# A change to a kernel

A Trainium2 kernel in raw Bass. Each change is traced through the code before it is run; then its result is given, and at the end why.

## The inputs

From the reference program:

~~~python
kernel_name = 'mk_seq_postln_d2_jaxref_r8_107ed4'
~~~

The reference program's inputs, by name, type and shape:

~~~text
L0_attn_x: float32 [16, 256, 128]
L0_attn_W_qkv: float32 [128, 384]
L0_attn_b_qkv: float32 [384]
L0_attn_W_proj: float32 [128, 128]
L0_attn_b_proj: float32 [128]
L0_ffn_q_nw: float32 [255, 128]
L0_ffn_q_nb: float32 [255]
L0_ffn_q_w1: float32 [256, 128, 16]
L0_ffn_q_b1: float32 [256, 16]
L0_ffn_q_w2: float32 [256, 16, 128]
L0_ffn_q_b2: float32 [256, 128]
L0_ffn_k_nw: float32 [255, 128]
L0_ffn_k_nb: float32 [255]
L0_ffn_k_w1: float32 [256, 128, 16]
L0_ffn_k_b1: float32 [256, 16]
L0_ffn_k_w2: float32 [256, 16, 128]
L0_ffn_k_b2: float32 [256, 128]
L0_ffn_v_nw: float32 [255, 128]
L0_ffn_v_nb: float32 [255]
L0_ffn_v_w1: float32 [256, 128, 16]
L0_ffn_v_b1: float32 [256, 16]
L0_ffn_v_w2: float32 [256, 16, 128]
L0_ffn_v_b2: float32 [256, 128]
L0_ffn_f_nw: float32 [255, 128]
L0_ffn_f_nb: float32 [255]
L0_ffn_f_w1: float32 [256, 128, 16]
L0_ffn_f_b1: float32 [256, 16]
L0_ffn_f_w2: float32 [256, 16, 128]
L0_ffn_f_b2: float32 [256, 128]
L1_attn_Wg: float32 [128, 128]
L1_attn_bg: float32 [128]
L1_attn_Wv: float32 [128, 128]
L1_attn_bv: float32 [128]
L1_attn_Wd: float32 [128, 128]
L1_attn_bd: float32 [128]
L1_ffn_Wqkv: float32 [6, 128, 3072]
L1_ffn_q_scale: float32 [6, 64]
L1_ffn_k_scale: float32 [6, 64]
L1_ffn_Wo: float32 [6, 1024, 128]
L1_ffn_ln_g: float32 [6, 128]
L1_ffn_ln_b: float32 [6, 128]
L1_ffn_W1: float32 [6, 128, 682]
L1_ffn_b1: float32 [6, 682]
L1_ffn_W2: float32 [6, 341, 128]
L1_ffn_b2: float32 [6, 128]
~~~

## The kernel

This version passes the check below. Parts that the changes do not touch are left out, as marked.

~~~python
from contextlib import ExitStack
import numpy as np
import concourse.bass as bass
from concourse import mybir
F32 = mybir.dt.float32
BF16 = mybir.dt.bfloat16
F32R = mybir.dt.float32r
U32 = mybir.dt.uint32
I32 = mybir.dt.int32
ALU = mybir.AluOpType
ACT = mybir.ActivationFunctionType
AX_X = mybir.AxisListType.X
SEQS = 16
T = 256
# ... lines 15 to 17 left out
def clear_semaphores(nc, semaphores):
    semaphores = list(semaphores.values())
    with nc.Block() as block:
        @block.gpsimd
        def _(pool):
            for semaphore in semaphores[0::4]:
                pool.sem_clear(semaphore)
        @block.vector
        def _(dve):
            for semaphore in semaphores[1::4]:
                dve.sem_clear(semaphore)
        @block.scalar
        def _(act):
            for semaphore in semaphores[2::4]:
                act.sem_clear(semaphore)
        @block.sync
        def _(sp):
            for semaphore in semaphores[3::4]:
                sp.sem_clear(semaphore)
# ... lines 37 to 46 left out
def causal_attention(nc, dram, X, rows_dram, ident):
    with ExitStack() as ctx:
# ... lines 49 to 88 left out
        banks = [ctx.enter_context(nc.psum_tensor(f"a_bank{i}", [128, 512], F32)) for i in range(8)]
# ... lines 90 to 92 left out
        s = {n: ctx.enter_context(nc.semaphore("a_" + n)) for n in names}
        ctx.callback(clear_semaphores, nc, s)
        def wait(eng, name, seq, per=1, part=None):
            if isinstance(seq, int) and not 0 <= seq < SEQS:
                return
            eng.wait_ge(s[name], seq * per + (per if part is None else part))
# ... lines 99 to 116 left out
        def _(sp):
# ... lines 118 to 124 left out
            for rows in rows_dram:
                for part in range(4):
                    sp.dma_start(rows.rearrange("(q p n) c -> q p (n c)", q=4, p=128)[part], zeros[:]).then_inc(s["rows_cleared"], 16)
            sp.wait_ge(s["rows_cleared"], 16 * 4 * len(rows_dram))
        @block.tensor
        def _(pe):
# ... lines 131 to 155 left out
            def score_banks(pair, mask, left, right, rows, j, left_late, right_late, par, done):
# ... lines 157 to 164 left out
                for n, g in enumerate(gs):
                    for job, i in pair:
                        at = slice(64 * (i % 2), 64 * (i % 2) + rows)
                        mm = nc.tensor.matmul(banks[job % 4][:, width * n:width * n + width], left[at, par, 2 * g + i // 2, left_late],
                                              right[at, par, 2 * g + i // 2, right_late], start=False, stop=n == len(gs) - 1,
# ... lines 170 to 204 left out
            def attend(t, par, G):
# ... lines 206 to 213 left out
                bank, at = banks[6 + G // 2], 256 * (G % 2)
                for tile in range(2):
                    for i in range(4):
                        rhs = PTa[:, par, i, G, :] if tile == 0 else PTb[:, par, i, G, :]
                        mm = nc.tensor.matmul(bank[32 * i:32 * i + 32, at + 128 * tile:at + 256], V[:, par, tile, 4 * G + i, :], rhs,
                                              start=tile == 0, stop=tile == 1, skip_group_check=True)
                mm.then_inc(s["pv_done"], 1)
            def values_turned(t, gp):
# ... lines 222 to 224 left out
                for tile in range(2):
                    for g in range(2):
                        at = 256 * tile + 128 * g
                        mm = nc.tensor.transpose(banks[6 + gp][:, at:at + 128], raw[:, gp, 256 * g + 128 * tile:256 * g + 128 * tile + 128],
# ... lines 229 to 307 left out
        def _(act):
            act.wait_ge(s["bias_done"], 1)
            act.wait_ge(s["memset_done"], 5)
            def first_piece(k, job):
# ... lines 312 to 315 left out
                for g in range(2):
                    G = 2 * (job % 4) + g
# ... lines 318 to 420 left out
        def _(dve):
# ... lines 422 to 426 left out
            def rest_of(k, job):
# ... lines 428 to 434 left out
                for g in range(2):
                    G = 2 * (job % 4) + g
# ... lines 437 to 498 left out
            def take_maxima_off(p, was, half):
# ... lines 500 to 502 left out
                for t in range(2):
                    wait(dve, "mt_done", p, 4, 2 * half + t + 1)
                    part = qs[:, was, 4 * half:4 * half + 4, 128 * t:128 * t + 128]
                    nc.vector.tensor_tensor(part, part, banks[2 * half + t][:].rearrange("p (g t) -> p g t", g=4), ALU.add)\
# ... lines 507 to 546 left out
    wqk[..., :n, :] = w[:, 0:2]
    bias = np.zeros((2, A_GP, 2, 8, A_DH), np.float32)
    bias[..., :n, :] = b[0:2]
    bias = bias.reshape(2, A_GP, 2, 64)
    bias[1, :, :, A_ROWS:A_AUG] = 1.0
    out = {"A_Wqk": wqk.reshape(D, 2, A_GP, 128), "A_qk_bias": bias.reshape(2, A_GP, 128).transpose(2, 0, 1)}
    out["A_Wv"] = w[:, 2].reshape(D, D)
    out["A_v_bias"] = b[2].reshape(D)
    out["A_Wp"] = np.asarray(i["L0_attn_W_proj"])
    out["A_p_bias"] = np.asarray(i["L0_attn_b_proj"]).reshape(D, 1)
    return out
def constants_a():
    late = np.triu(np.ones((128, 128), bool), 1)
    q = np.zeros((128, 256), np.float32)
    q[:, 128:][late] = NEG
    k = np.zeros((128, 256), np.float32)
    k[:, :128][late.T] = NEG
    later = np.zeros((2, 8, A_DH, 2, 2), np.float32)
    for qk, pieces in enumerate((Q_PIECES, K_PIECES)):
        for block, piece in enumerate(pieces):
            later[:, block, :, qk, 0] = -1.0 if piece >= 2 else 0.0
            later[:, block, :, qk, 1] = -1.0 if piece == 3 else 0.0
    b = lambda a: a.astype(mybir.dt.np(BF16))
    eye = np.eye(128, dtype=np.float32)
    return {"A_later": later.reshape(128, 2, 2), "neg_ident": b(-eye), "ident_b": b(eye), "mask_q": b(q), "mask_k": b(k)}
DEPTH = 8
LEAVES = 2 ** DEPTH
LW = 16
NG = 8
GT = SEQS * T // NG
CHUNKS = 32
CHUNK_LEAVES = LEAVES // CHUNKS
SLOTS = 64
SG = 4
SGROUPS = SLOTS // SG
NT = SEQS * T // 128
PIECES = 3
BROWS = CHUNK_LEAVES * (PIECES + 1)
ROW = D + BROWS // 2
# ... lines 586 to 591 stand in the diff
BT = BATCH * T
BTILES = BT // 128
def standardise(nc, dram, X, XN, ident):
    with ExitStack() as ctx:
        def sb(name, shape, dt=F32):
            return ctx.enter_context(nc.sbuf_tensor("n_" + name, shape, dt))
        mean_w = sb("mean_w", [128, 128])
        var_w = sb("var_w", [128, 1])
        eps = sb("eps", [128, 1])
        xc = sb("xc", [128, 4, BT])
        xsq = sb("xsq", [128, 3, BT])
        sd = sb("sd", [128, 2, BTILES])
        root = sb("root", [128, 2, BTILES])
        inv = sb("inv", [128, 2, BTILES])
        ps = ctx.enter_context(nc.psum_tensor("n_ps", [128, 2, 512], F32))
        ps_var = ctx.enter_context(nc.psum_tensor("n_var", [128, 2, 512], F32))
        ps_inv = ctx.enter_context(nc.psum_tensor("n_spread", [128, 2, 512], F32))
        names = "memset_done mean_done xc_ready xsq_ready var_done sd_ready root_ready inv_ready spread_done xn_ready".split()
        s = {n: ctx.enter_context(nc.semaphore("n_" + n)) for n in names}
        ctx.callback(clear_semaphores, nc, s)
        block = ctx.enter_context(nc.Block())
        @block.tensor
        def _(pe):
            pe.wait_ge(s["memset_done"], 3)
            def mean(b):
                if b >= 2:
                    pe.wait_ge(s["xc_ready"], b - 1)
                nc.tensor.matmul(ps[:, b % 2, :], mean_w[:], X[:, BATCH * b:BATCH * b + BATCH, PAD:], start=True, stop=True)\
                    .then_inc(s["mean_done"], 1)
            def var(b):
                pe.wait_ge(s["xsq_ready"], b + 1)
                if b >= 2:
                    pe.wait_ge(s["sd_ready"], b - 1)
                for t in range(BTILES):
                    mm = nc.tensor.matmul(ps_var[:, b % 2, t:t + 1], xsq[:, b % 3, 128 * t:128 * t + 128], var_w[:],
                                          start=True, stop=True)
                mm.then_inc(s["var_done"], 1)
            def spread(b):
                pe.wait_ge(s["inv_ready"], b + 1)
# ... lines 631 to 686 left out
def routed_feed_forwards(nc, dram, src, modules, act_func, rows_dram, out_dram, scattered, gathered, bias_dram, table, pos, ident):
    with ExitStack() as ctx:
# ... lines 689 to 698 left out
        restart = sb("restart", [128, 16, NT])
# ... lines 700 to 712 left out
        place = spare[:, 1024:2048].rearrange("p (c t) -> p c t", t=NT)
# ... lines 714 to 716 left out
        oc_sets = sb("oc", [128, sets, CHUNKS, NT], BF16)
        mod8_sets = sb("mod8", [128, sets, NT, BROWS], BF16)
# ... lines 719 to 723 left out
        pos_f = sb("pos_f", [128, NT])
        pos_i = sb("pos_i", [128, NT], U32)
        pos_row = sb("pos_row", [128, NT], U32)
        pos_slot = sb("pos_slot", [128, NT], U32)
# ... lines 728 to 733 left out
        rows = sb("rows", [128, NT, ROW])
# ... lines 735 to 747 left out
        py = ctx.enter_context(nc.psum_tensor(f"{tag}_ps_y", [128, 512], F32))
# ... lines 749 to 752 left out
        s = {n: ctx.enter_context(nc.semaphore(f"{tag}_{n}")) for n in names}
# ... lines 754 to 771 left out
        def run(eng, step):
            for q in range(UNROLL):
                step(q, q)
            with eng.Fori(1, n_steps // UNROLL) as turn:
                for u in range(UNROLL):
                    step(turn * UNROLL + u, u)
            for q in range(n_steps, n_steps + 2):
                step(q, q % UNROLL)
        def live(q):
            return not isinstance(q, int) or 0 <= q < n_steps
        def field(packed, j):
            return (packed >> 6 * j) & 63
        @block.sync
        def _(sp):
            for dst, name in consts:
                sp.dma_start(dst[:], dram[name]).then_inc(s["consts_in"], 16)
            for m, (name, _, _) in enumerate(modules):
                sp.dma_start(nodes[:, m], dram[name + "_nw"]).then_inc(s["nodes_in"], 16)
                sp.dma_start(node_b[:, m], dram[name + "_nb"]).then_inc(s["nodes_in"], 16)
                sp.dma_start(table_base[:, m, :], dram["table_base"][modules[m][2]:modules[m][2] + 1, :]).then_inc(s["nodes_in"], 16)
            for m, (name, _, _) in enumerate(modules):
                sp.dma_start(bias_rows[:, m, :].rearrange("p (h n) -> p h n", h=2), dram[name + "_b"].rearrange("(h p) n -> p h n", h=2))\
                    .then_inc(s["bias_in"], 16)
            def load_weights(m):
                name, _, half = modules[m]
                quarter = CHUNKS // 4
                for part in range(4):
                    at = CHUNKS * half + quarter * part
                    sp.dma_start(table[:, at:at + quarter, :], dram[name + "_w"][:, quarter * part:quarter * part + quarter, :])\
                        .then_inc(s[f"w_in{m}"], 16)
            for m in range(n_mod):
                sp.dma_start(B[leaf_rows(m)[1], :, :], dram["leaf_mask"]).then_inc(s["mask_in"], 16)
            for m in range(n_mod):
                for piece in range(PIECES):
                    sp.wait_ge(s["bias_split"], 5 * m + 2 * piece + 1)
                    for h in range(2):
                        sp.dma_start(bias_dram[m][16 * h:16 * h + 16, CHUNK_LEAVES * piece:CHUNK_LEAVES * piece + CHUNK_LEAVES, :],
                                     bias_parts[:, m, piece, 256 * h:256 * h + 256]).then_inc(s["bias_out"], 16)
            sp.wait_ge(s["bias_out"], 16 * 2 * PIECES * n_mod)
            load_weights(0)
            for m in range(n_mod):
                sp.dma_start(B[leaf_rows(m)[0], :, :], bias_dram[m].rearrange("c r n -> r c n")).then_inc(s["b_in"], 16)
            if n_mod > 1:
                load_weights(1)
            def load(k):
                m, first = divmod(k, SGROUPS // 2)
                if k >= SRING:
                    sp.wait_ge(s["xt_done"], 2 * (k - SRING) + 2)
                if first == 0:
                    sp.wait_ge(scattered[m], 16 * NT)
                sp.dma_start(xrow[:, k % SRING], rows_dram[m][128 * WIDE * first:128 * WIDE * (first + 1)].rearrange("(p j) c -> p j c", j=WIDE))\
                    .then_inc(s[f"in{k % SRING}"], 16)
            def store(k):
                m, first = divmod(k, SGROUPS // 2)
                sp.wait_ge(s["y_ready"], 2 * k + 2)
                sp.dma_start(out_dram[m][128 * WIDE * first:128 * WIDE * (first + 1)].rearrange("(p j) c -> p j c", j=WIDE),
                             yrow[:, k % 2].rearrange("p (j c) -> p j c", j=WIDE)).then_inc(s[f"y_out{k % 2}"], 16)
                if first == SGROUPS // 2 - 1 and m + 2 < n_mod:
                    load_weights(m + 2)
            for k in range(n_steps // 2 + SRING + 1):
                if k < n_steps // 2:
                    load(k)
                if k >= SRING + 1:
                    store(k - SRING - 1)
        @block.tensor
        def _(pe):
            pe.wait_ge(s["nodes_in"], 48 * n_mod)
            def build_rows(k):
                if k >= 2:
                    pe.wait_ge(s["rows_ready"], k - 1)
                for t in range(4):
                    at = 512 * k + 128 * t
                    mm = nc.tensor.transpose(rows_bank(k)[:, 128 * t:128 * t + 128], src[:, at:at + 128], ident[:])
                mm.then_inc(s["rows_done"], 1)
            def route_bits(g, j):
                m = g // NG
                if g >= 2:
                    pe.wait_ge(s["onehot_ready"], 2 * g - 3 + j)
                nc.tensor.matmul(route_bank(g)[:, j, :], nodes[:, m, 128 * j:128 * j + 128], src[:, (g % NG) * GT:(g % NG + 1) * GT],
                                 start=True, stop=True).then_inc(s["bits_done"], 1)
            def match(g, j):
                if g == 0 and j == 0:
                    pe.wait_ge(s["consts_in"], 16 * len(consts))
                pe.wait_ge(s["bits_ready"], 2 * g + 2)
                for half in range(2):
                    mm = nc.tensor.matmul(route_bank(g)[:, j, :], paths[:, half, 128 * j:128 * j + 128], bits[:, g % 2, half, :],
                                          start=half == 0, stop=half == 1)
                mm.then_inc(s["match_done"], 1)
            def token_onehots(g):
                w = CHUNKS + BROWS
                pe.wait_ge(s["onehot_ready"], 2 * g + 2)
                if g >= 1:
# ... lines 864 to 869 left out
            def counts(m, h):
# ... lines 871 to 882 left out
                part = oc_sets[:, m % 2, 16 * h:16 * h + 16, :].rearrange("p c t -> p (c t)")
                nc.tensor.matmul(totals, ones_b[:], part, start=True, stop=True)
                nc.tensor.matmul(later, later_rows[:], part, start=True, stop=True).then_inc(s["cnt_done"], 1)
            def turn(q, u):
                r, at = u // 2 % SRING, SG * (u % 2)
# ... lines 888 to 892 left out
                for j in range(SG):
                    nc.tensor.transpose(px[:, 128 * j:128 * j + 128], xrow[:, r, at + j, 0:D], ident[:])
                for j in range(SG):
                    mm = nc.tensor.matmul(pl[0:BROWS, 128 * j:128 * j + 128], xrow[:, r, at + j, D:ROW].bitcast(BF16), ident_b[:],
# ... lines 897 to 914 left out
            def second(q, u, packed):
# ... lines 916 to 918 left out
                for j in range(SG):
                    cols = slice(128 * j, 128 * j + 128)
                    w = table[:, bass.ds(field(packed, j), 1), 128:256].rearrange("p o n -> p (o n)")
# ... lines 922 to 952 left out
            def step(q, u):
                packed = None
                if live(q - 2):
                    packed = pe.value_load(chunk_no[0:1, bass.ds(q - 2, 1)], min_val=0, max_val=64 ** SG - 1)
                if live(q):
                    turn(q, u)
# ... lines 959 to 964 left out
        def _(act):
            w = CHUNKS + BROWS
            def rows_taken(k):
                act.wait_ge(s["rows_done"], k + 1)
                nc.scalar.activation(rows[:, 4 * k:4 * k + 4, 0:D], rows_bank(k)[:].rearrange("p (t d) -> p t d", d=D), ACT.Copy)\
# ... lines 970 to 978 left out
            def token_onehots(g):
                m, at = divmod(g, NG)
                act.wait_ge(s["oc_done"], g + 1)
                if m >= 2 and at == 0:
# ... lines 983 to 985 left out
                nc.scalar.activation(oc_sets[:, m % 2, :, 4 * at:4 * at + 4].rearrange("p c t -> p t c"), tiles[:, :, 0:CHUNKS], ACT.Copy)\
                    .then_inc(s["oc_ready"], 1)
                nc.scalar.activation(mod8_sets[:, m % 2, 4 * at:4 * at + 4, :], tiles[:, :, CHUNKS:], ACT.Copy).then_inc(s["oc_ready"], 1)
# ... lines 989 to 1011 left out
                if g < n_groups + 1:
                    match(g - 1, 0)
                    match(g - 1, 1)
                if n_mod > 1 and 2 <= g < NG + 2:
                    rows_taken(g - 2)
            if n_mod == 1:
                for k in range(NG):
                    rows_taken(k)
            def step(q, u):
                if live(q):
                    turned(q, u)
                if live(q - 1):
                    hidden(q - 1, (u - 1) % UNROLL)
                if live(q - 2):
                    outputs(q - 2, (u - 2) % UNROLL)
            run(act, step)
        @block.gpsimd
        def _(pool):
            nc.gpsimd.memset(ones_b[:], 1.0).then_inc(s["memset_done"], 1)
            nc.gpsimd.memset(ones_c[:], 1.0).then_inc(s["memset_done"], 1)
            nc.gpsimd.memset(restart[:], 1.0).then_inc(s["restart_set"], 1)
            pool.wait_ge(s["restart_set"], 1)
            nc.gpsimd.memset(restart[:, :, 0:1], 0.0).then_inc(s["memset_done"], 1)
            nc.gpsimd.memset(zero_row[:], 0.0).then_inc(s["memset_done"], 1)
            pool.wait_ge(s["bias_in"], 16 * n_mod)
            for m in range(n_mod):
                source = bias_rows[:, m, :]
                rest = bias_rest[:, m, :]
                nc.gpsimd.tensor_copy(bias_parts[:, m, 0, :], source).then_inc(s["bias_split"], 1)
                pool.wait_ge(s["bias_split"], 5 * m + 1)
                nc.gpsimd.tensor_tensor(rest, source, bias_parts[:, m, 0, :], ALU.subtract).then_inc(s["bias_split"], 1)
                pool.wait_ge(s["bias_split"], 5 * m + 2)
                nc.gpsimd.tensor_copy(bias_parts[:, m, 1, :], rest).then_inc(s["bias_split"], 1)
                pool.wait_ge(s["bias_split"], 5 * m + 3)
                nc.gpsimd.tensor_tensor(rest, rest, bias_parts[:, m, 1, :], ALU.subtract).then_inc(s["bias_split"], 1)
                pool.wait_ge(s["bias_split"], 5 * m + 4)
                nc.gpsimd.tensor_copy(bias_parts[:, m, 2, :], rest).then_inc(s["bias_split"], 1)
            def scatter(m):
                pool.wait_ge(s["oc_ready"], 2 * NG * (m + 1))
                if m == 0:
                    pool.wait_ge(s["rows_ready"], NG)
                else:
                    pool.wait_ge(scattered[m - 1], 16 * NT)
                nc.gpsimd.tensor_copy(rows[:, :, D:ROW].bitcast(BF16), mod8_sets[:, m % 2]).then_inc(s["mod_ready"], 1)
# ... lines 1056 to 1061 stand in the diff
                if m == 0:
                    pool.wait_ge(s["chunk_ready"], 2 * n_mod)
# ... lines 1064 to 1069 stand in the diff
                scatter(m)
            for m in range(n_mod - 1):
                gather(m)
            for half in range(2):
                pool.wait_ge(s[f"y_out{half}"], 16 * SGROUPS // 4 * n_mod)
            for m in range(n_mod - 1):
                pool.wait_ge(gathered[m], 16 * NT)
        @block.vector
        def _(dve):
            dve.wait_ge(s["memset_done"], 4)
            dve.wait_ge(s["nodes_in"], 48 * n_mod)
            def route_bits(g, j):
                dve.wait_ge(s["bits_done"], 2 * g + j + 1)
                if g >= 2:
                    dve.wait_ge(s["match_done"], 2 * g - 2)
                nc.vector.scalar_tensor_tensor(bits[:, g % 2, j, :], route_bank(g)[:, j, :], node_b[:, g // NG, j:j + 1],
                                               zero_row[:].to_broadcast([128, GT]), ALU.add, ALU.is_gt).then_inc(s["bits_ready"], 1)
            def places(m, h):
                totals, later = count_banks(m, h)
                dve.wait_ge(s["cnt_done"], 2 * m + h + 1)
                half = slice(16 * h, 16 * h + 16)
                part = place[:, half, :].rearrange("p c t -> p (c t)")
                nc.vector.tensor_tensor_scan(part, restart[:].rearrange("p c t -> p (c t)"), totals, 0.0, ALU.mult, ALU.add)\
                    .then_inc(s["before_ready"], 1)
                dve.wait_ge(s["before_ready"], 2 * m + h + 1)
                nc.vector.tensor_scalar(tiles_i[:, half], place[:, half, NT - 1], 127.0, None, ALU.add).then_inc(s["count_ready"], 1)
                dve.wait_ge(s["count_ready"], 6 * m + (1 if h == 0 else 2))
                nc.vector.tensor_tensor(part, part, later, ALU.add).then_inc(s["place_ready"], 1)
            def tiles_of_chunks(m):
                nc.vector.tensor_scalar(tiles_s[:], tiles_i[:], 7, None, ALU.logical_shift_right).then_inc(s["count_ready"], 1)
                dve.wait_ge(s["count_ready"], 6 * m + 3)
                nc.vector.tensor_copy(tiles_f[:], tiles_s[:]).then_inc(s["count_ready"], 1)
                dve.wait_ge(s["count_ready"], 6 * m + 4)
                nc.vector.tensor_tensor_scan(tiles_end[:], ones_c[:], tiles_f[:], 0.0, ALU.mult, ALU.add).then_inc(s["count_ready"], 1)
                dve.wait_ge(s["count_ready"], 6 * m + 5)
                nc.vector.tensor_tensor(tiles_at[:], tiles_end[:], tiles_f[:], ALU.subtract).then_inc(s["count_ready"], 1)
                dve.wait_ge(s["count_ready"], 6 * m + 6)
            def places_in_tiles(m):
                dve.wait_ge(s["place_ready"], 2 * m + 2)
                nc.vector.scalar_tensor_tensor(place, tiles_at[:].unsqueeze(2).to_broadcast([128, CHUNKS, NT]), 128.0, place,
                                               ALU.mult, ALU.add).then_inc(s["tiles_ready"], 1)
                dve.wait_ge(s["tiles_ready"], 3 * m + 1)
                nc.vector.tensor_tensor(place, place, oc_sets[:, m % 2], ALU.mult).then_inc(s["tiles_ready"], 1)
                dve.wait_ge(s["tiles_ready"], 3 * m + 2)
            def positions(m):
                nc.vector.tensor_reduce(pos_f[:], place.rearrange("p c t -> p t c"), AX_X, ALU.add).then_inc(s["tiles_ready"], 1)
                dve.wait_ge(s["tiles_ready"], 3 * m + 3)
                nc.vector.tensor_copy(pos_i[:], pos_f[:]).then_inc(s["row_ready"], 1)
                dve.wait_ge(s["row_ready"], 5 * m + 1)
# ... lines 1119 to 1124 left out
                nc.vector.tensor_tensor(pos[:, m, :], pos_row[:], pos_i[:], ALU.bitwise_or).then_inc(s["pos_ready"], 1)
# ... lines 1126 to 1142 left out
            def slot_weights(m, q, u):
# ... lines 1144 to 1147 left out
                packed = dve.value_load(chunk_no[0:1, bass.ds(q, 1)], min_val=0, max_val=64 ** SG - 1)
                for j in range(SG):
                    nc.vector.tensor_copy(W1[:, u % 2, j, :], table[:, bass.ds(field(packed, j), 1), 0:128].rearrange("p o n -> p (o n)"))\
                        .then_inc(s["w1_ready"], 1)
                    leaf = (packed >> 6 * j) & (CHUNKS - 1)
                    nc.vector.tensor_copy(B_slot[:, u, j, :], B[32 * m:32 * m + 32, bass.ds(leaf, 1), :].rearrange("p o n -> p (o n)"))\
                        .then_inc(s["b_ready"], 1)
            for g in range(n_groups + 1):
# ... lines 1156 to 1160 left out
                for m in range(last):
                    at = g - NG * m - NG
                    if at in (3, 4):
                        places(m, at - 3)
                    if at == 4:
                        tiles_of_chunks(m)
                    if at == 5:
                        places_in_tiles(m)
                    if at == 6:
                        positions(m)
                    if at == 7:
                        slots_passed(m)
                    if at == 8:
                        chunks_of_slots(m)
            if n_mod > 1:
                dve.wait_ge(s["mask_in"], 16 * n_mod)
                dve.wait_ge(s["b_in"], 16 * n_mod)
                dve.wait_ge(s["w_in0"], 64)
                slot_weights(0, 0, 0)
                slot_weights(0, 1, 1)
            places(last, 0)
            places(last, 1)
            tiles_of_chunks(last)
            places_in_tiles(last)
            positions(last)
            if n_mod > 1:
                slot_weights(0, 2, 2)
                slot_weights(0, 3, 3)
            slots_passed(last)
            chunks_of_slots(last)
            if n_mod == 1:
                dve.wait_ge(s["mask_in"], 16 * n_mod)
                dve.wait_ge(s["b_in"], 16 * n_mod)
                dve.wait_ge(s["w_in0"], 64)
                for u in range(UNROLL):
                    slot_weights(0, u, u)
            for m in range(n_mod):
                dve.wait_ge(s[f"w_in{m}"], 64)
                first = SGROUPS // UNROLL * m
                with dve.Fori(max(first, 1), first + SGROUPS // UNROLL) as turn:
                    for u in range(UNROLL):
# ... lines 1202 to 1207 stand in the diff
    with ExitStack() as ctx:
        def sb(name, shape, dt=F32):
            return ctx.enter_context(nc.sbuf_tensor("t_" + name, shape, dt))
        QK = sb("QK", [128, 2, 512])
        mx = sb("mx", [128, 2, 2])
        nm = sb("nm", [128, 2, 2])
        P = sb("P", [128, 2, 2, T])
        den = sb("den", [128, 2, 2])
        rden = sb("rden", [128, 2, 2])
        Pn = sb("Pn", [128, 2, 2, T])
        PT = sb("PT", [128, 2, 2, T])
        ps_qk = ctx.enter_context(nc.psum_tensor("t_qk", [128, 2, 512], F32))
        ps_s = ctx.enter_context(nc.psum_tensor("t_s", [128, 2, 512], F32))
        ps_t = ctx.enter_context(nc.psum_tensor("t_t", [128, 2, 512], F32))
        ps_o = ctx.enter_context(nc.psum_tensor("t_o", [128, 2, 512], F32))
        names = "tq_done qk_ready s_done mx_ready nm_ready p_ready rden_ready pn_ready pt_done pt_ready o_done y_ready".split()
        s = {n: ctx.enter_context(nc.semaphore("t_" + n)) for n in names}
        ctx.callback(clear_semaphores, nc, s)
        scale = float(D) ** -0.5
        block = ctx.enter_context(nc.Block())
        @block.gpsimd
        def _(pool):
            gather_rows(nc, V, v_dram, pos, 2, v_arrived)
            for part in range(PARTS):
                pool.wait_ge(v_arrived[part], 16 * NT // PARTS)
        @block.tensor
        def _(pe):
            def turned(k):
                if k >= 2:
                    pe.wait_ge(s["qk_ready"], k - 1)
                for n, rows in enumerate((Q, K)):
                    for t in range(2):
                        at = 256 * n + 128 * t
                        mm = nc.tensor.transpose(ps_qk[:, k % 2, at:at + 128], rows[:, 2 * k + t, :], ident[:])
                mm.then_inc(s["tq_done"], 1)
            def scores(k):
                pe.wait_ge(s["qk_ready"], k + 1)
                if k >= 2:
                    pe.wait_ge(s["p_ready"], 2 * k - 2)
# ... lines 1247 to 1251 left out
            def weights_turned(k):
# ... lines 1253 to 1255 left out
                for tq in range(2):
                    for tk in range(2):
                        at = T * tk + 128 * tq
                        mm = nc.tensor.transpose(ps_t[:, k % 2, at:at + 128], Pn[:, k % 2, tq, 128 * tk:128 * tk + 128], ident[:])
                mm.then_inc(s["pt_done"], 1)
            def attend(k):
                pe.wait_ge(s["pt_ready"], k + 1)
                pe.wait_ge(v_arrived[k * PARTS // SEQS], 16 * NT // PARTS)
# ... lines 1264 to 1304 left out
        def _(dve):
# ... lines 1306 to 1322 left out
            def residual(k):
                dve.wait_ge(s["o_done"], k + 1)
                part = XN[:, k * T:(k + 1) * T]
                nc.vector.tensor_tensor(part, part, ps_o[:, k % 2, 0:T], ALU.add).then_inc(s["y_ready"], 1)
# ... lines 1327 to 1333 left out
def add_and_norm(nc, dram, X, Y, tag, ident, leaf=None, out=None, s_out=None):
    with ExitStack() as ctx:
# ... lines 1336 to 1344 left out
        ps = ctx.enter_context(nc.psum_tensor(f"{tag}_ps", [128, 2, 512], F32))
# ... lines 1346 to 1348 left out
        s = {n: ctx.enter_context(nc.semaphore(f"{tag}_{n}")) for n in names}
        ctx.callback(clear_semaphores, nc, s)
        if leaf is not None:
            F, f_dram, pos, f_arrived = leaf
# ... lines 1353 to 1366 left out
        def _(pe):
            pe.wait_ge(s["memset_done"], 2)
            def turned(b):
                pe.wait_ge(f_arrived[b * PARTS // NB], 16 * NT // PARTS)
# ... lines 1371 to 1424 left out
        def _(pool):
            nc.gpsimd.memset(eps[:], 1e-5).then_inc(s["memset_done"], 1)
            nc.gpsimd.memset(mean_w[:], 1.0 / D).then_inc(s["memset_done"], 1)
            if leaf is not None:
                gather_rows(nc, F, f_dram, pos, 0, f_arrived)
                for part in range(PARTS):
                    pool.wait_ge(f_arrived[part], 16 * NT // PARTS)
# ... lines 1432 to 1439 left out
        def _(dve):
            def presummed(b):
                part = flat(Y[:, BT * b:BT * b + BT])
                nc.vector.tensor_tensor(part, part, pair(b), ALU.add).then_inc(s["presum"], 1)
# ... lines 1444 to 1476 left out
def fast_feedforward_block(nc, dram, X, rows_dram, out_dram, scattered, gathered, arrived, bias_dram, ident):
    with ExitStack() as ctx:
        XN = ctx.enter_context(nc.sbuf_tensor("b_XN", [128, SEQS * T], F32))
        Q = ctx.enter_context(nc.sbuf_tensor("b_Q", [128, NT, D], F32))[:]
        table = ctx.enter_context(nc.sbuf_tensor("b_table", [128, 2 * CHUNKS, 256], F32))[:]
        pos = ctx.enter_context(nc.sbuf_tensor("b_pos", [128, 3, NT], U32))
# ... lines 1483 to 1486 left out
        routed_feed_forwards(nc, dram, XN, [("q", Q, 1), ("k", K, 0), ("v", V, 1)], ACT.Relu, rows_dram, out_dram,
                             scattered[0:3], gathered, bias_dram[0:3], table, pos, ident)
        leaf_attention(nc, XN, Q, K, V, out_dram[2], pos, arrived[0], ident)
        routed_feed_forwards(nc, dram, XN, [("f", Q, 1)], ACT.Gelu, rows_dram, out_dram, scattered[3:], gathered, bias_dram[3:], table, pos, ident)
        add_and_norm(nc, dram, X, XN, "l", ident, leaf=(Q, out_dram[0], pos, arrived[1]))
def layouts_b(i):
    out = {}
    for m in "qkvf":
# ... lines 1495 to 1536 left out
def gated_scan(nc, dram, X, X0, W_whole, s_w, ident, W, bias):
    with ExitStack() as ctx:
# ... lines 1539 to 1551 left out
        ps = ctx.enter_context(nc.psum_tensor("c_gates", [128, GATE_BANKS, 512], F32))
# ... lines 1553 to 1557 left out
        s = {n: ctx.enter_context(nc.semaphore("c_" + n)) for n in names}
# ... lines 1559 to 1697 left out
WIN = 32
# ... lines 1699 to 1709 left out
def local_attention_layers(nc, dram, X, XM, W_whole, s_w):
    with ExitStack() as ctx:
# ... lines 1712 to 1763 left out
        G = sb("d_G", [128, HCH, 128])
# ... lines 1765 to 1777 left out
        s = {n: ctx.enter_context(nc.semaphore("d_" + n)) for n in names}
        ctx.callback(clear_semaphores, nc, s)
        def wait(eng, name, t, ahead=0, per=1, part=None):
# ... lines 1781 to 1783 left out
            eng.wait_ge(s[name], tile * per + (per if part is None else part) + (X_READY_AHEAD if name == "x_ready" else 0))
# ... lines 1785 to 1864 left out
        def _(sp):
# ... lines 1866 to 1870 left out
            def of_layer(name, l):
                return dram[name][bass.ds(l, 1)]
# ... lines 1873 to 1880 left out
            def spread(t):
# ... lines 1882 to 1890 left out
                for odd in range(2):
                    at = 64 * odd
                    if t.par == 1:
                        sp.dma_start(VW[at:at + 32, 1, 0, :], V[96:128, 0, odd, :]).then_inc(done, 16)
                    sp.dma_start(VW[at + 32:at + 64, t.par, 0, :], V[0:32, t.par, odd, :]).then_inc(done, 16)
                    sp.dma_start(VW[at:at + 64, t.par, 2, :], V[32:96, t.par, odd, :]).then_inc(done, 16)
# ... lines 1897 to 1939 left out
        def _(pe):
# ... lines 1941 to 1985 left out
            def turn(ps, source, done):
# ... lines 1987 to 1989 left out
            def queries_turned(t):
# ... lines 1991 to 1996 left out
                turn(qt_pair, lambda hp: rc[:, t.par, 0, hp * 128:hp * 128 + 128], "tq_done")
            def keys_turned(t):
# ... lines 1999 to 2006 left out
                turn(kt_pair, lambda hp: rc[:, t.par, 1, hp * 128:hp * 128 + 128], "tk_done")
            def scores(t):
# ... lines 2009 to 2020 left out
                at = 128 * t.par
                for hp in range(HP):
                    for odd in range(2):
                        rows = slice(64 * odd, 64 * odd + 64)
                        for w in range(4):
                            mm = nc.tensor.matmul(
                                s_pair[WIN * w:WIN * w + WIN, odd, hp * DH:hp * DH + DH],
                                QT[rows, hp, WIN * w:WIN * w + WIN],
                                KT[rows, hp, at + WIN * w:at + WIN * w + 2 * WIN], start=False, stop=hp == HP - 1,
                                skip_group_check=True)
                mm.then_inc(s["s_done"], 1)
            def probabilities_turned(t):
# ... lines 2033 to 2038 left out
                turn(pt_pair, lambda hp: P[:, hp, :, :].rearrange("p a d -> p (a d)"), "pt_done")
# ... lines 2040 to 2043 left out
            def attend(t):
# ... lines 2045 to 2049 left out
                for hp in range(HP):
                    for odd in range(2):
                        rows = slice(64 * odd, 64 * odd + 64)
                        for w in range(4):
                            mm = nc.tensor.matmul(
                                o_pair[WIN * w:WIN * w + WIN, odd, hp * DH:hp * DH + DH],
                                PT[rows, hp, WIN * w:WIN * w + WIN],
                                window_values(t, w, odd)[:, hp * DH:hp * DH + DH], start=True, stop=True)
                mm.then_inc(s["pv_done"], 1)
            def attention_turned(t):
# ... lines 2060 to 2067 left out
                turn(ot_pair, lambda hp: On[:, hp, :, :].rearrange("p a d -> p (a d)"), "ot_done")
# ... lines 2069 to 2156 left out
        def _(act):
            act.wait_ge(s["memset_done"], 5)
            def squares(t, half, qk, j):
# ... lines 2160 to 2162 left out
                wait(act, f"{qk}{j}_done", t)
                wait(act, f"ss{qk}_ready", t, -1)
                if j == 0:
                    wait(act, f"r{qk}0_ready", t)
                nc.scalar.activation(sq[:, half, 512 * j:512 * j + 512], ps[:, j, :], ACT.Square).then_inc(s[f"s{qk}{j}_ready"], 1)
# ... lines 2168 to 2180 left out
            def take_keys_turned(t):
# ... lines 2182 to 2185 left out
                at = WIN + 128 * t.par
                nc.scalar.activation(KT[:, :, at:at + 128], kt_pair[:].rearrange("p a (h t) -> p (a h) t", t=128), ACT.Copy)\
# ... lines 2188 to 2278 left out
        def _(pool):
# ... lines 2280 to 2285 left out
            def two_halves(t, target, source, ready):
                for half in range(2):
                    if half:
                        wait(pool, ready, t, per=2, part=1)
                    pool.sem_inc(s["gate_pool"], 1)
                    rows = slice(64 * half, 64 * half + 64)
                    nc.gpsimd.tensor_copy(target[rows], columns(source, t, half)[rows]).then_inc(s[ready], 1)
# ... lines 2293 to 2312 left out
            def add_sine_part(t, half, qk):
                if not t.live:
                    return
                wait(pool, f"r{qk}0_ready", t)
                wait(pool, f"r{qk}1_ready", t)
                if qk == "k":
# ... lines 2319 to 2321 left out
                for a in range(2):
                    nc.gpsimd.tensor_tensor(own[:, :, a, :], own[:, :, a, :], other[:, :, 1 - a, :], ALU.add).then_inc(s[f"add{qk}_ready"], 1)
            def unit_length(t, half, qk):
# ... lines 2325 to 2327 left out
                wait(pool, f"add{qk}_ready", t, 0, 2)
                if qk == "q":
                    wait(pool, "xs2_ready", t, -4, 2)
                nc.gpsimd.tensor_tensor(heads(rc[:, t.par, half, :]), heads(rc[:, t.par, half, :]),
                                        inv[:, t.par, half, :].unsqueeze(2).to_broadcast([128, HEADS, DH]), ALU.mult)\
                    .then_inc(s[f"fin{qk}_ready"], 1)
# ... lines 2334 to 2353 left out
        def _(dve):
# ... lines 2355 to 2381 left out
            def rotated(t, half, qk, j):
# ... lines 2383 to 2385 left out
                wait(dve, f"{qk}{j}_done", t)
                wait(dve, f"t{qk}_done", t, -2)
                wait(dve, f"add{qk}_ready", t, -1, 2)
                if j == 1:
                    wait(dve, f"s{qk}1_ready", t)
# ... lines 2391 to 2394 left out
                ins.then_inc(s[f"r{qk}{j}_ready"], 1)
            def squared_lengths(t, half, qk):
                if not t.live:
                    return
                wait(dve, f"s{qk}0_ready", t)
                wait(dve, f"s{qk}1_ready", t)
                wait(dve, "len_ready", t, -1)
                nc.vector.tensor_reduce(ss[:, half, :], heads(sq[:, half, :]), AX_X, ALU.add).then_inc(s[f"ss{qk}_ready"], 1)
# ... lines 2403 to 2494 left out
def constants():
# ... lines 2496 to 2507 left out
    for par in range(2):
        rows = slice(128 * par, 128 * par + 128)
        for half_, s in ((0, scale), (1, np.float32(1.0) / scale)):
            rotary[:, par, half_, 0] = cos[rows] * s[rows]
            rotary[:, par, half_, 1] = sin[rows] * sign * s[rows]
# ... lines 2513 to 2519 left out
    rows = np.tile((np.arange(2 * WIN)[:, None, None] == row_of[None]).astype(np.float32), (2, 1, 1)).astype(mybir.dt.np(BF16))
    centre = np.eye(128, dtype=np.float32) - np.float32(1.0 / 128)
    return {"ident": np.eye(128, dtype=np.float32), "rotary": rotary, "window_mask": mask, "window_rows": rows, "centre": centre}
def layouts_d(i):
    a = lambda n: np.asarray(i["L1_ffn_" + n])
    w = a("Wqkv").reshape(LAYERS, D, 3, 2, 512)
    v = a("Wqkv").reshape(LAYERS, D, 3, HP, 2, DH)[:, :, 2].transpose(0, 1, 3, 2, 4).reshape(LAYERS, D, 2, HEAD_COLS)
    chunks = {"q0": w[:, :, 0, 0], "q1": w[:, :, 0, 1], "k0": w[:, :, 1, 0], "k1": w[:, :, 1, 1], "v0": v[:, :, 0], "v1": v[:, :, 1]}
    one_more = lambda x: np.concatenate([x, x[:1]])
    out = {"Wqkv": one_more(np.stack([chunks[n] for n in CHUNK_OF], 2))}
    out["qk_scale"] = one_more(np.stack([a("q_scale"), a("k_scale")], 1))
    out["Wo"] = a("Wo")
    out["W1"] = a("W1")
    w2 = np.zeros((LAYERS, HCH * 128, D), np.float32)
    w2[:, :HID] = a("W2")
    out["W2"] = np.ascontiguousarray(w2.reshape(LAYERS, HCH, 128, D).transpose(0, 2, 1, 3))
    b1 = np.zeros((LAYERS, 2, HCH * 128), np.float32)
    b1[:, :, :HID] = a("b1").reshape(LAYERS, 2, HID)
    side = lambda n: [b1[:, n, 128 * c:128 * c + 128] for c in range(HCH)]
    out["vecs_n"] = np.stack([a("ln_g"), a("ln_b")], 2)
    out["vecs_a"] = np.stack(side(0) + [a("b2")], 2)
    out["vecs_g"] = np.stack(side(1), 2)
    return out
def build(nc, dram, out):
    with ExitStack() as ctx:
        X = ctx.enter_context(nc.sbuf_tensor("X", [128, SEQS, STRIDE], F32))
        ident = ctx.enter_context(nc.sbuf_tensor("ident", [128, 128], F32))
        C_W = ctx.enter_context(nc.sbuf_tensor("c_W", [128, 3, 128], F32))
        C_bias = ctx.enter_context(nc.sbuf_tensor("c_bias", [128, 3], F32))
        s_in = ctx.enter_context(nc.semaphore("x_in"))
        s_const = ctx.enter_context(nc.semaphore("const_in"))
        s_out = ctx.enter_context(nc.semaphore("x_out"))
        with nc.Block() as block:
            @block.sync
            def _(sp):
                sp.dma_start(X[:, :, PAD:], dram["x"].rearrange("d (b t) -> d b t", t=T)).then_inc(s_in, 16)
                sp.dma_start(ident[:], dram["ident"]).then_inc(s_const, 16)
                sp.dma_start(C_W[:], dram["C_W"]).then_inc(s_const, 16)
                sp.dma_start(C_bias[:], dram["C_bias"]).then_inc(s_const, 16)
                sp.wait_ge(s_in, 16)
                sp.wait_ge(s_const, 48)
        rows_dram = [nc.dram_tensor(f"leaf_rows{n}", (SLOTS * 128, ROW), F32).ap() for n in range(3)]
        out_dram = [nc.dram_tensor(f"leaf_out{n}", (SLOTS * 128, D), F32).ap() for n in range(3)]
        scattered = [ctx.enter_context(nc.semaphore(f"leaf_scattered_{name}")) for name in "qkvf"]
        gathered = [ctx.enter_context(nc.semaphore(f"leaf_gathered_{name}")) for name in "qk"]
        arrived = [[ctx.enter_context(nc.semaphore(f"leaf_arrived_{name}{part}")) for part in range(PARTS)] for name in "vf"]
        bias_dram = [nc.dram_tensor(f"leaf_bias_{name}", (CHUNKS, CHUNK_LEAVES * PIECES, 256), BF16).ap() for name in "qkvf"]
        causal_attention(nc, dram, X, rows_dram, ident)
        fast_feedforward_block(nc, dram, X, rows_dram, out_dram, scattered, gathered, arrived, bias_dram, ident)
        X0 = ctx.enter_context(nc.sbuf_tensor("X0", [128, SEQS * T], F32))
        W_whole = ctx.enter_context(nc.sbuf_tensor("d_W_whole", [128, W_CHUNKS, 512], F32))
        s_w = ctx.enter_context(nc.semaphore("w_whole_in"))
        gated_scan(nc, dram, X, X0, W_whole, s_w, ident, C_W, C_bias)
        with ExitStack() as inner:
            XM = inner.enter_context(nc.sbuf_tensor("XM", [128, SEQS, STRIDE], F32))
            local_attention_layers(nc, dram, X, XM, W_whole, s_w)
        add_and_norm(nc, dram, X, X0, "o", ident, out=out, s_out=s_out)
def kernel(**inputs):
    import concourse.bacc as _bacc
    from concourse.bass_utils import run_bass_kernel_spmd as _run
    nc = _bacc.Bacc("TRN2", target_bir_lowering=False, num_devices=1)
    arrays = {"x": np.asarray(inputs["L0_attn_x"]).reshape(SEQS * T, D).T}
    for part in (constants(), constants_a(), constants_b(), layouts_a(inputs), layouts_b(inputs), layouts_c(inputs),
                 layouts_d(inputs)):
        arrays.update(part)
    dram = {}
    for name, a in arrays.items():
        arrays[name] = a = np.ascontiguousarray(a)
        dram[name] = nc.dram_tensor(name + "_dram", a.shape, mybir.dt.from_np(a.dtype), kind="ExternalInput").ap()
    out = nc.dram_tensor("out_dram", (D, SEQS * T), F32, kind="ExternalOutput").ap()
    build(nc, dram, out)
    r = _run(nc, [{name + "_dram": a for name, a in arrays.items()}], core_ids=[0])
    return np.ascontiguousarray(r.results[0]["out_dram"].T).reshape(SEQS, T, D)
~~~

## The check

Each version is built for the chip and then run in the instruction-level simulator with its race detector on. The run must end, and the outputs must be finite and agree with the reference within bounds. A version can fail by a data race, a semaphore race, a deadlock, NaN or inf, wrong values, a read of memory that it has not written, or a refusal by the build. The simulator fills memory that was never written with NaN and refuses most reads of bytes that still belong to an earlier tile. The race detector takes semaphore waits and drains, with what follows from them, as order. Queue order serves between TensorE's matmuls and transposes, except in the row-tile case below; on another engine it does not order a compute instruction's write after an earlier compute instruction's read, whatever the distance. It also counts as data races, when nothing orders them, two engines on one PSUM bank and 32-partition quadrant, reads included; two matmuls from different row tiles of one tiling mode into one bank and quadrant; and two Pool instructions in which different Q7 cores both read or both write the same 16 partitions, the cores being counted from each operand's start partition. A wait on an engine's compute instruction covers its earlier compute instructions. Most reads of SBUF or PSUM bytes last written under another tensor's name are refused, padding included.

## Change 1, to the kernel above

~~~diff
--- before.py
+++ after.py
@@ -586,6 +586,7 @@
 SRING = 2
 UNROLL = 4
 PARTS = 4
+IN_FLIGHT = 4
 WIDE = 2 * SG
 BATCH = 2
 NB = SEQS // BATCH
@@ -1056,6 +1057,8 @@
                 pool.wait_ge(s["mod_ready"], m + 1)
                 pool.wait_ge(s["pos_ready"], m + 1)
                 for t in range(NT):
+                    if t >= IN_FLIGHT:
+                        pool.wait_ge(scattered[m], 16 * (t - IN_FLIGHT + 1))
                     nc.gpsimd.indirect_dma_start(rows_dram[m], bass.IndirectOffsetOnAxis(ap=pos[:, m, t:t + 1], axis=0),
                                                  rows[:, t, :], None).then_inc(scattered[m], 16)
             def gather(m):
@@ -1064,6 +1067,8 @@
                 for half in range(2):
                     pool.wait_ge(s[f"y_out{half}"], 16 * SGROUPS // 4 * (m + 1))
                 for t in range(NT):
+                    if t >= IN_FLIGHT:
+                        pool.wait_ge(gathered[m], 16 * (t - IN_FLIGHT + 1))
                     nc.gpsimd.indirect_dma_start(modules[m][1][:, t, :], None, out_dram[m],
                                                  bass.IndirectOffsetOnAxis(ap=pos[:, m, t:t + 1], axis=0)).then_inc(gathered[m], 16)
             for m in range(n_mod):
@@ -1202,6 +1207,9 @@
                         slot_weights(m, turn * UNROLL + u, u)
 def gather_rows(nc, target, source, pos, m, arrived):
     for t in range(NT):
+        part, at = divmod(t - IN_FLIGHT, NT // PARTS)
+        if t >= IN_FLIGHT:
+            nc.gpsimd.wait_ge(arrived[part], 16 * (at + 1))
         nc.gpsimd.indirect_dma_start(target[:, t, :], None, source, bass.IndirectOffsetOnAxis(ap=pos[:, m, t:t + 1], axis=0))\
             .then_inc(arrived[t // (NT // PARTS)], 16)
 def leaf_attention(nc, XN, Q, K, V, v_dram, pos, v_arrived, ident):
~~~

### Trace

1. The diff, hunk by hunk.
   - Hunk 1 adds the Python constant `IN_FLIGHT = 4` at module level.
   - Hunk 2, in `scatter(m)`, adds a Pool wait on `scattered[m]` before the indirect DMAs from t = 4.
   - Hunk 3, in `gather(m)`, adds the same on `gathered[m]`.
   - Hunk 4, in `gather_rows`, adds a Pool wait on `arrived[part]`, with `part, at = divmod(t - IN_FLIGHT, NT // PARTS)`.
   - No buffer, bank or shape changes.

2. Names and counts. `NT = SEQS * T // 128` = 16·256/128 = 32, and `PARTS` = 4, so `NT // PARTS` = 8. `IN_FLIGHT` stands at module level before every function that uses it. `scattered` has four semaphores ("qkvf"), `gathered` two, and `arrived` two lists of four. All are entered in `build`, outside the dictionaries given to `clear_semaphores`, and each is used by one module only. The second feed-forward call gets `scattered[3:]`, so its `scattered[0]` is the semaphore of f, starting at 0.

3. Can an added wait hang? In `scatter`, t = 4 waits for 16·1 after four DMAs are issued (64 available). t = 17 waits for 16·14 = 224 with 17 issued (272). t = 31 waits for 16·28 = 448 with 31 issued (496). Each threshold lies below what earlier DMAs bring, and none of those DMAs needs a later Pool instruction. No cycle arises.

4. Does the index in `gather_rows` hold? t = 0 gives `divmod(-4, 8)` = (-1, 4), but the wait is guarded by `t >= IN_FLIGHT`. t = 4 gives (0, 0): `arrived[0]` ≥ 16. t = 11 gives (0, 7): `arrived[0]` ≥ 128, with all eight of part 0 issued. t = 12 gives (1, 0): `arrived[1]` ≥ 16, with t = 8 to 11 issued on it. t = 31 gives (3, 3): `arrived[3]` ≥ 64, with t = 24 to 30 issued. These end, and the indices are legal.

5. Which increments can meet the wait at t = 4 in `scatter(0)`? The DMAs t = 0, 1, 2 and 3 are issued with nothing between them, each with `.then_inc(scattered[m], 16)`. The wait is for 16. The line means "t = 0 has landed", but the count can be filled by parts of t = 1, 2 or 3. The Trainium skill's DMA page says completion increments come one per SDMA engine, that those engines finish independently, and that two DMAs in flight on one semaphore let a wait for the earlier one's multiple pass before it has fully landed. Pool queue order therefore does not fix which increments are counted.

6. Does a later trip restore an order? At t = 5 the wait is for 32 with t = 0 to 4 issued (80 possible). The previous wait proved only a sum of 16, not that t = 0 is done, so any mix of the five can reach 32. At t = 31 it is 448 out of 496. The ambiguity stays on every trip.

7. Could it be harmless? Data: each scatter reads its own `rows[:, t, :]`, and each gather writes its own `[:, t, :]` of the target. The consumers that need data wait for full totals: `sp.wait_ge(scattered[m], 16 * NT)`, `pool.wait_ge(gathered[m], 16 * NT)` and `v_arrived[...]` ≥ 16·8 = 128. No value depends on the partial waits, so neither stale data nor wrong numbers follow. The check, however, also judges waits themselves: one that different increments can meet is a fault, even if no data hangs on it.

8. Did the earlier code hold such a wait? In the printed lines, one-shot transfers are waited for by their full sum (64 on `w_in`, 48·n_mod on `nodes_in`). Ring transfers use one semaphore per slot (`in{k % SRING}`, `y_out{k % 2}`), and `load(k)` first waits on `xt_done`. `arrived` is split into four so that each part is waited for by its full 128. Partial thresholds with several DMAs open are new here.

9. The other two places. `gather(m)` at t = 4 waits for `gathered[m]` ≥ 16 with four open, the same shape. `gather_rows` at t = 4 waits for `arrived[0]` ≥ 16 with four open. Only t = 11, 19 and 27 wait for a complete part total (128), which is unambiguous. Both repeat the finding.

10. Weighing. No hang, no bad index and no data dependence on the new waits. The first place met is `scatter(0)` at t = 4, where four DMAs share `scattered[0]` and the threshold is 16. It is present on every schedule. The forecast is a semaphore race; what remains open is whether the detector treats DMAs of one Pool queue as completing in order, for which the Trainium skill gives no support.

Verdict before the run: it fails with a semaphore race (chance of passing: 20 in 100).

### Result

The version failed with a semaphore race.

~~~text
SemaphoreRace: Pool (I-5464) waits for semaphore $103 leaf_scattered_q >= 16, which can be met by Pool (I-5452) (incremented it to 16) and also by Pool (I-5461) (incremented it to 64): on hardware the wait may pass after either.
~~~

## Trying a fix

Steps 5 and 10 found it: at t = 4, threshold 16 on `leaf_scattered_q` accepts I-5452 (count 16) or I-5461 (count 64). A repair must count every DMA issued so far; step 9's two places need it too. Draining fours keeps the limit and needs no semaphores.

~~~diff
--- before.py
+++ after.py
@@ -1058,6 +1058,6 @@
                 pool.wait_ge(s["pos_ready"], m + 1)
                 for t in range(NT):
-                    if t >= IN_FLIGHT:
-                        pool.wait_ge(scattered[m], 16 * (t - IN_FLIGHT + 1))
+                    if t and t % IN_FLIGHT == 0:
+                        pool.wait_ge(scattered[m], 16 * t)
                     nc.gpsimd.indirect_dma_start(rows_dram[m], bass.IndirectOffsetOnAxis(ap=pos[:, m, t:t + 1], axis=0),
                                                  rows[:, t, :], None).then_inc(scattered[m], 16)
@@ -1068,6 +1068,6 @@
                     pool.wait_ge(s[f"y_out{half}"], 16 * SGROUPS // 4 * (m + 1))
                 for t in range(NT):
-                    if t >= IN_FLIGHT:
-                        pool.wait_ge(gathered[m], 16 * (t - IN_FLIGHT + 1))
+                    if t and t % IN_FLIGHT == 0:
+                        pool.wait_ge(gathered[m], 16 * t)
                     nc.gpsimd.indirect_dma_start(modules[m][1][:, t, :], None, out_dram[m],
                                                  bass.IndirectOffsetOnAxis(ap=pos[:, m, t:t + 1], axis=0)).then_inc(gathered[m], 16)
@@ -1208,6 +1208,6 @@
 def gather_rows(nc, target, source, pos, m, arrived):
     for t in range(NT):
-        part, at = divmod(t - IN_FLIGHT, NT // PARTS)
-        if t >= IN_FLIGHT:
+        part, at = divmod(t - 1, NT // PARTS)
+        if t and t % IN_FLIGHT == 0:
             nc.gpsimd.wait_ge(arrived[part], 16 * (at + 1))
         nc.gpsimd.indirect_dma_start(target[:, t, :], None, source, bass.IndirectOffsetOnAxis(ap=pos[:, m, t:t + 1], axis=0))\
~~~

At t = 4, 8, ..., 28 each wait takes the whole sum issued: 16·t, or 64 and 128 on `arrived[part]`. Later increments are issued after the wait, so none can fill it, and at most four DMAs of a loop are open. Every total is reachable without a later instruction, and the final totals stay. The small risk is another wait, hidden so far, that the detector had not reached. Chance of passing: 93 in 100.

The patched version passed the check.

The pass confirms that waits for everything issued so far end the race. The patch removes the partial waits in all three loops, though none was tested alone, and the version was not run on a chip. The try's "must count every DMA issued so far" holds here for each semaphore, not for the whole loop: one semaphore for each of the four places in flight would also be a repair by the rule, and would keep the sliding window. It adds more order than the limit needs: the in-flight count falls to zero after every four, so the sliding window's overlap within a loop is given up. The printed lines show no other place to mend.

## Why change 1 failed

Among DMAs on one semaphore, an increment that a wait does not count is safe only when it is ordered after the wait, or after the increments that the wait counted. The DMAs t = 1 to 3 are ordered after neither. The Trainium skill's DMA page says why one queue does not help: SDMA engines finish independently, so DMAs sharing a semaphore can fill an earlier one's threshold. Before the change, waits on it were for `16 * NT`.

On a chip the partial wait could pass early, but only the throttle loosens: every consumer of the data waits for a full total, so values would hold (not run). Only the checker objects.

The trace in hindsight. Step 5 decided it and holds. Step 6's thresholds, 32 of 80 at t = 5 and 448 of 496 at t = 31, recount correctly.

The failing run settles the doubt left in step 10: the detector does not take DMAs of one Pool queue as completing in order. Step 9's further places, `gather(m)` and `gather_rows`, were not named by the message. The patched version waits there only for all that has been issued on the semaphore, so the pass does not show whether each would have failed alone. Step 7's claim that data stays sound rests on printed full-total waits and was not run.

To carry over. When a change throttles DMAs with a wait for part of a shared semaphore's total, count the DMAs on it that can be issued before the wait passes. If they can bring more than the threshold, different completions can meet the wait, unless those it leaves uncounted are ordered after the ones it counts. Issue from one queue does not give that order, and the check objects even when no data depends on the wait.
